# A change to a kernel

A Trainium2 kernel in Tile. Each change is traced through the code before it is run; then its result is given, and at the end why.

## The inputs

From the reference program:

~~~python
kernel_name = 'mk_adj_resnorm_d4_adj_64_5ce835'
~~~

The reference program's inputs, by name, type and shape:

~~~text
x: float32 [3327, 64]
adj: float32 [3327, 3327]
L0_gnn_t: float32 [1]
L1_gnn_att_W: float32 [128, 1]
L1_gnn_att_b: float32 [1]
L2_gnn_W: float32 [2, 128, 64]
L3_gnn_weight: float32 [64, 64]
L3_gnn_bias: float32 [64]
~~~

## The kernel

This version passes the check below. Parts that the changes do not touch are left out, as marked.

~~~python
from contextlib import ExitStack
import numpy as np
import concourse.bass as bass
import concourse.tile as tile
from concourse import mybir
from concourse.masks import make_identity
from concourse._compat import with_exitstack
F32 = mybir.dt.float32
BF16 = mybir.dt.bfloat16
I16 = mybir.dt.int16
I32 = mybir.dt.int32
AF = mybir.ActivationFunctionType
ALU = mybir.AluOpType
AX = mybir.AxisListType
PSUM = bass.MemoryType.PSUM
P = 128
N = 3327
NB = 26
NP = NB * P
D = 64
CW = 416
HALF = NP // 2
NBH = NB // 2
def slot(jb):
    return 2 * (jb % NBH) + jb // NBH
CPH = HALF // CW
QW = NP // 4
CPQ = QW // CW
EARLY = 4
LATE = 2
UNDER_WAY = 4
LN_EPS = 1e-5
MIN_NORM = 1e-15
ATANH_MAX = float(np.float32(1.0 - 1e-7))
# ... lines 35 to 38 left out
MIN_VAR = 1e-6
LOG_NORM = float(np.arctanh(np.float64(ATANH_MAX)))
CUBIC_LEAD = -0.4082944518361063
CUBIC_ROOT = -1.39229596292
CUBIC_SHIFT = 0.0453813261445
CUBIC_REST = 1.75705840270866
NEIGH = 100
GROUP = 3
# ... lines 47 to 52 stand in the diff
    tc: tile.TileContext,
    x_in: bass.AP,
    adjT: bass.AP,
    att_w: bass.AP,
    att_b: bass.AP,
    w2: bass.AP,
    w3: bass.AP,
    b3: bass.AP,
    out: bass.AP,
):
    nc = tc.nc
    const = ctx.enter_context(tc.tile_pool(name="const", bufs=1))
    small = ctx.enter_context(tc.tile_pool(name="small", bufs=2))
    xpool = ctx.enter_context(tc.tile_pool(name="xpool", bufs=2))
    early = ctx.enter_context(tc.tile_pool(name="early", bufs=1))
    dram = ctx.enter_context(tc.tile_pool(name="dram", bufs=1, space=bass.MemoryType.DRAM))
    x0 = xpool.tile([P, NB, D], F32, tag="x", name="x0")
    for h, queue in enumerate((nc.sync, nc.scalar)):
        queue.dma_start(
            x0[:, h::2, :], x_in[h * HALF : (h + 1) * HALF].rearrange("(c p) d -> p c d", p=P)
        )
    ident = const.tile([P, P], F32, name="ident")
    make_identity(nc, ident)
    lj = const.tile([P, NB, D], F32, name="lj")
    in_order = ExitStack()
    in_order.enter_context(
        tc.manual_schedule(
            engines={
                mybir.EngineType.PE, mybir.EngineType.Activation, mybir.EngineType.DVE,
                mybir.EngineType.Pool, mybir.EngineType.SP,
# ... lines 83 to 85 left out
    ones = const.tile([P, 1], F32, name="ones")
    nc.vector.memset(ones, 1.0)
    attw_dg = const.tile([P, 4], F32, name="attw_dg")
    nc.vector.memset(attw_dg, 0.0)
    attb_sb = const.tile([P, 1], F32, name="attb_sb")
# ... lines 91 to 96 left out
    nc.sync.dma_start(attb_sb, att_b.partition_broadcast(P))
    warm = const.tile([P, 1], F32, name="warm_r")
    nc.scalar.activation(warm, ones, AF.Sqrt)
    kept = {}
    for jb in range(NB - 1, NB - EARLY - 1, -1):
        kept[jb] = early.tile([P, NP], F32, name=f"kept_{jb}")
    def keep(blocks):
        for jb in blocks:
# ... lines 105 to 111 stand in the diff
    nc.gpsimd.memset(b3_sb, 0.0)
    attw_sb = const.tile([D, 2], F32, name="attw_sb")
    with nc.allow_non_contiguous_dma(reason="two short columns"):
        for h in range(2):
            rows = slice(h * D, (h + 1) * D)
            nc.sync.dma_start(
                w2_dg[rows, :, rows], w2.rearrange("k (t p) d -> p (k t) d", p=D)
            )
            nc.sync.dma_start(w3_dg[rows, rows], w3)
        nc.sync.dma_start(b3_sb[:D, :], b3.rearrange("(d o) -> d o", o=1))
        nc.sync.dma_start(attw_sb, att_w.rearrange("(t d) o -> d (t o)", d=D))
    real = const.tile([P, NB], F32, name="real")
# ... lines 124 to 127 left out
    )
    tri_f = const.tile([P, P], F32, name="tri_f")
    nc.gpsimd.memset(tri_f, -STEP)
    nc.gpsimd.affine_select(
        out=tri_f, in_=tri_f, compare_op=ALU.is_gt, fill=0.0, base=0,
        pattern=[[-1, P]], channel_multiplier=1,
    )
    nc.gpsimd.affine_select(
# ... lines 136 to 142 stand in the diff
        nc.vector.memset(center[rows, rows], -1.0 / D)
    nc.vector.tensor_tensor(center, center, ident, ALU.add)
    center_4 = center.unsqueeze(1).to_broadcast([P, 4, P])
    center2 = const.tile([P, D], F32, name="center2")
    nc.vector.tensor_tensor(center2, center[:, :D], center[:, D:], ALU.add)
    all_m = const.tile([P, P + 2], F32, name="all_m")
    nc.vector.tensor_copy(all_m[:, :P], ident)
    nc.vector.tensor_copy(all_m[:, P:], ident[:, D - 1 :: D])
    for h in range(2):
        rows, last = slice(h * D, (h + 1) * D), slice((h + 1) * D - 1, (h + 1) * D)
        nc.vector.tensor_scalar(all_m[rows, last], ident[rows, last], -1.0, None, ALU.add)
    but_last = const.tile([P, 2], F32, name="but_last")
# ... lines 155 to 157 left out
    tri = const.tile([P, P], BF16, name="tri")
    rest = const.tile([P, P], BF16, name="rest")
    def block(pool, jb, **kw):
        at = pool.tile([P, NP], F32, **kw)
        nc.sync.dma_start(at, adjT[jb * P : (jb + 1) * P, :])
        return at
    fours = [(g, min(4, NBH - g)) for g in range(0, NBH, 4)]
    threes = [(g, min(3, NBH - g)) for g in range(0, NBH, 3)]
    def bc(v, width=D):
        return v.unsqueeze(2).to_broadcast([P, NB, width])
    def stat(tag):
        return small.tile([P, NB], F32, tag=tag, name=tag)
    def dot(nat, a, b, tag):
        prod = nat.tile([P, NB, D], F32, tag="prod", name=f"prod_{tag}")
        if a is b:
            nc.scalar.activation(prod, a, AF.Square)
# ... lines 174 to 176 left out
        nc.vector.tensor_reduce(r, prod, axis=AX.X, op=ALU.add)
# ... lines 178 to 189 left out
    def layernorm(nat, h, xn):
        mean = stat("ln_mean")
        nc.vector.tensor_reduce(mean, h, axis=AX.X, op=ALU.add)
        nc.vector.tensor_scalar(mean, mean, 1.0 / D, None, ALU.mult)
        nc.vector.tensor_tensor(h, h, bc(mean), ALU.subtract)
        var = dot(nat, h, h, "ln_var")
        nc.vector.tensor_scalar(var, var, 1.0 / D, LN_EPS, ALU.mult, ALU.add)
        nc.vector.tensor_tensor(xn, h, bc(rsqrt(var, "ln")), ALU.mult)
    def to_columns(ps, src, width, dst, name):
        for g in range(0, NB, 4):
            n = min(4, NB - g)
            pt = ps.tile([P, 4 * P], F32, tag="pt", name=f"pt_{name}_{g}")
            for c in range(n):
                nc.tensor.transpose(pt[:width, c * P : (c + 1) * P], src[:, slot(g + c), :], ident)
            copy = nc.vector.tensor_copy if (g // 4) % 2 else nc.scalar.copy
            copy(dst[:width, g * P : (g + n) * P], pt[:width, : n * P])
    def by_half(v):
        return v.rearrange("p (n h) d -> p n h d", h=2)
    def stack_columns(ps, src, dst, name):
        pairs = by_half(src)
        for g in range(0, NBH, 4):
            n = min(4, NBH - g)
            pt = ps.tile([P, 4 * P], F32, tag="pt", name=f"pt_{name}_{g}")
            for c in range(n):
                nc.tensor.transpose(
                    pt[:, c * P : (c + 1) * P],
                    pairs[:, g + c].rearrange("p h d -> p (h d)"),
                    ident,
                )
            copy = nc.vector.tensor_copy if (g // 4) % 2 else nc.scalar.copy
            copy(dst[:, g * P : (g + n) * P], pt[:, : n * P])
    def to_rows(ps, src, width, name):
        per = 512 // width
        for g, n in ((0, 7), (7, 6), (13, 7), (20, 6)):
            pt = ps.tile([P, per, width], F32, tag="pr", name=f"pr_{name}_{g}")
            for c in range(n):
                nc.tensor.transpose(
                    pt[:, c, :], src[:width, (g + c) * P : (g + c + 1) * P], ident[:width, :width]
                )
            yield g, n, pt[:, :n, :]
    def layer_3_constants():
        nc.gpsimd.tensor_copy(tri, tri_f)
        nc.gpsimd.tensor_scalar(rest, tri_f, -1.0, -STEP, ALU.mult, ALU.add)
        nc.gpsimd.tensor_scalar(w3_dg, w3_dg, float(2**27), None, ALU.mult)
    @with_exitstack
    def layers(ctx, x2, kept, ready, ahead_ctx, strm):
        cols = ctx.enter_context(tc.tile_pool(name="cols", bufs=2, reuse_waits="tile"))
        more_ctx = ExitStack()
        more = more_ctx.enter_context(tc.tile_pool(name="more", bufs=2, reuse_waits="tile"))
        l3m = None
        in_order = ctx.enter_context(ExitStack())
        in_order.enter_context(tc.manual_schedule(engines={mybir.EngineType.PE}))
        steps = [(h, jb) for h in range(2) for jb in range(NB - 1, -1, -1)]
        mask, ws = {}, {}
        def masks(q):
            nonlocal l3m
            if l3m is None:
                more_ctx.close()
                l3m = ctx.enter_context(
                    tc.tile_pool(name="l3m", bufs=AHEAD + 3, reuse_waits="tile")
                )
            if q >= len(steps):
                return
            h, jb = steps[q]
            half = slice(h * HALF, (h + 1) * HALF)
            if jb in kept:
                at = kept[jb][:, half]
            else:
                at = l3w.tile([P, HALF], F32, tag="ah", bufs=4, name=f"ah_{h}_{jb}")
                nc.sync.dma_start(at, adjT[jb * P : (jb + 1) * P, half])
            mask[q] = l3m.tile([P, HALF], BF16, tag="mask", name=f"mask_{h}_{jb}")
            nc.vector.tensor_scalar(mask[q], at, 0.0, None, ALU.not_equal)
        groups = fours
        def to_stack(ps, src, dst, g, n, copy, name):
            pt = ps.tile([P, 4 * P], F32, tag="pt", name=f"pt_{name}_{g}")
            for c in range(n):
                nc.tensor.transpose(
                    pt[:, c * P : (c + 1) * P],
                    by_half(src)[:, g + c].rearrange("p h d -> p (h d)"), ident,
                )
            copy(dst[:, g * P : (g + n) * P], pt[:, : n * P])
        def node_products(ps, hT, w, g, n, name):
            pt = ps.tile([P, 4, 2, D], F32, tag="pn", name=f"pn_{name}_{g}")
            for c in range(n):
                nc.tensor.matmul(
                    pt[:, c].rearrange("p h d -> p (h d)"),
                    hT[:, (g + c) * P : (g + c + 1) * P], w, start=True, stop=True,
# ... lines 277 to 294 stand in the diff
                groups = fours if k else threes
                def top(i, copy=nc.vector.tensor_copy):
                    g, n = groups[i]
                    pn = node_products(l2p, hT, w2_dg[:, 2 * k, :], g, n, f"l2_{k}")
                    copy(by_half(hw)[:, g : g + n], pn)
                def bottom(c):
                    nc.tensor.matmul(
                        acc[c], w2_dg[:, 2 * k + 1, :], hT[:, c * CW : (c + 1) * CW],
                        start=c not in begun, stop=False, skip_group_check=True,
                    )
                    begun.add(c)
                def add(c, jb, last=False):
                    for h in range(2):
                        o = h * HALF + c * CW
                        nc.tensor.matmul(
                            acc[c][h * D : (h + 1) * D, :], hw[:, slot(jb), :],
                            blocks[jb][:, o : o + CW], start=c not in begun, stop=last,
                            skip_group_check=True,
# ... lines 313 to 322 stand in the diff
                    turned(0)
                    turned(1)
                    top(0, nc.scalar.copy)
                    turned(2)
                    top(1)
                    for c in range(CPH):
                        add(c, order[0])
                    turned(3)
                    top(2)
                    turned(4)
                    top(3)
                    for c in range(CPH):
                        add(c, order[1])
# ... lines 336 to 341 stand in the diff
                else:
                    top(0)
                    bottom(0)
                    bottom(1)
                    top(1)
                    bottom(2)
                    for c in range(CPH - 1):
                        add(c, order[0])
                    top(2)
                    bottom(CPH - 1)
                    add(CPH - 1, order[0])
# ... lines 353 to 355 left out
                for i, jb in enumerate(order):
                    if jb not in blocks:
                        if len(seen) % (UNDER_WAY + 2) < 2 and (k == 0 or len(seen) < 2):
                            blocks[jb] = held[jb] = block(more, jb, tag="bt", name=f"bt_l2_{k}_{jb}")
                        else:
                            blocks[jb] = block(strm, jb, tag="at", name=f"at_l2_{k}_{jb}")
                        seen[jb] = blocks[jb]
                    for c in range(CPH):
                        add(c, jb)
# ... lines 365 to 374 stand in the diff
        def count(c, mat, q, start):
            for e in range(2):
                of = slice((2 * c + e) * CW, (2 * c + e + 1) * CW)
                nc.tensor.matmul(
# ... lines 379 to 397 stand in the diff
            first = steps[q + 1][1] == NB - 1
            if not first:
                count(c, rest, q, False)
            count(c, tri, q + 1, first)
        def rsqrt_of(v, w):
            nc.vector.tensor_scalar(v, v, 1.0 / D, LN_EPS, ALU.mult, ALU.add)
            return rsqrt(v, "ln", w)
        def spread(v, n):
            return v.unsqueeze(2).to_broadcast([P, n, D])
        ahead_ctx.close()
        kept = {jb: at for jb, at in kept.items() if jb >= NB - EARLY}
        l3n = ctx.enter_context(tc.tile_pool(name="l3n", bufs=1, reuse_waits="tile"))
# ... lines 410 to 492 stand in the diff
        acc, later = {}, []
        def acc_tile(name):
            return l3a.tile([P, 2, 512], F32, tag="acc", name=name)
        def products(q, c):
            h, jb = steps[q]
            first, last = jb == NB - 1, jb == 0
            if first:
                acc[h, c] = acc_tile(f"acc3_{h}_{c}")[:, :, :CW]
            def high(q, c):
                for e in range(2):
                    nc.tensor.matmul(
                        acc[h, c][:, e, :], s12[:, slot(jb)].rearrange("p t d -> p (t d)"),
                        ws[q, c][:, e, :], start=first, stop=last,
                    )
            later.append((q, c))
            if not last:
                high(q, c)
            if c and (len(later) == 2 * GROUP or last):
                for ql, cl in later:
                    for e in range(2):
                        nc.tensor.matmul(
                            acc[h, cl][e * D : (e + 1) * D, e, :], s3[:, slot(steps[ql][1]), :],
                            ws[ql, cl][:, e, :], start=False, stop=False,
                        )
                later.clear()
                if last:
                    high(q, 0)
                    high(q, 1)
        def sums_out(h):
            accT = cols.tile([P, HALF], F32, tag="hT", name=f"accT_{h}")
            to = [
                accT[:, 2 * c * CW : 2 * (c + 1) * CW].rearrange("p (e k) -> p e k", e=2)
                for c in range(2)
            ]
            nc.scalar.activation(to[0], acc[h, 0], AF.Identity, bias=b3_sb)
            nc.vector.tensor_scalar(to[1], acc[h, 1], b3_sb, None, ALU.add)
            return accT
        def half_out(h, accT):
            pr = acc_tile(f"pr_o_{h}").rearrange("p e k -> p (e k)")[:, : NBH * D]
            pr = pr.rearrange("p (n d) -> p n d", d=D)
            xh, hh, sh = (by_half(t)[:, :, h] for t in (x3, hid, sq))
            for b in range(NBH):
                nc.tensor.matmul(
                    pr[:, b, :], accT[:, b * P : (b + 1) * P], center2, start=True, stop=True
                )
            v = small.tile([P, NBH], F32, tag="v_out", name=f"v_out_{h}")
            parts = (slice(0, 8), slice(8, NBH))
            yield
            for s in parts:
                nc.vector.tensor_tensor(hh[:, s], pr[:, s], xh[:, s], ALU.add)
                nc.scalar.activation(sh[:, s], hh[:, s], AF.Square)
            yield
            for s in parts:
                nc.vector.tensor_reduce(v[:, s], sh[:, s], axis=AX.X, op=ALU.add)
            yield
            r = rsqrt_of(v, NBH)
            yield
            for s in parts:
                nc.vector.tensor_tensor(
                    hh[:, s], hh[:, s], spread(r[:, s], s.stop - s.start), ALU.mult
                )
                o = h * HALF
                last = min(s.stop, (N - o) // P)
                nc.sync.dma_start(
                    out[o + s.start * P : o + last * P].rearrange("(c p) d -> p c d", p=P),
                    hh[:, s.start : last],
                )
                if last < s.stop:
# ... lines 561 to 582 stand in the diff
        def l1_stat(name):
            return l1.tile([P, NB], F32, name=name)
        aa, g1, ga, xn, rxn, gs, gs2, gk, lpn = (
            l1_stat(name) for name in ("aa", "g1", "ga", "xn", "rxn", "gs", "gs2", "gk", "lpn")
        )
        s, inv_s, gas, dl, al, xf, lf, rb = (
            l1_stat(name) for name in ("s", "inv_s", "gas", "dl", "al", "xf", "lf", "rb")
        )
# ... lines 591 to 593 left out
        flag = l1.tile([1, 1], I32, name="flag")
        xc = xpool.tile([P, NB, D], F32, tag="x", name="xc")
        vec, sca = nc.vector.tensor_tensor, nc.vector.tensor_scalar
        stt = nc.vector.scalar_tensor_tensor
        with tc.tile_pool(name="l1a", bufs=1) as l1a, tc.tile_pool(
            name="l1ap", bufs=1, space=PSUM
        ) as l1ap:
            v = l1a.tile([P, NB], F32, name="v")
            sums = l1a.tile([P, NB], F32, name="sums")
            sq = l1a.tile([P, NB, D], F32, name="sq_c")
            xT = l1a.tile([P, HALF], F32, name="xT_0")
            idle = l1ap.tile([P, 4 * P], F32, name="idle")
            for _ in range(3):
                nc.tensor.matmul(idle, ident, center_4, start=True, stop=True)
            pw = l1ap.tile([P, 4], F32, name="pw")
            attw_c = l1a.tile([P, 4], F32, name="attw_c")
            halves = (slice(0, None, 2), slice(1, None, 2))
            for h in halves:
                nc.vector.tensor_reduce(sums[:, h], x0[:, h, :], axis=AX.X, op=ALU.add)
            for h in halves:
                stt(
                    xc[:, h, :], sums[:, h].unsqueeze(2).to_broadcast([P, NBH, D]), -1.0 / D,
                    x0[:, h, :], op0=ALU.mult, op1=ALU.add,
                )
            for h, c in zip(halves, (x0, xc)):
                nc.gpsimd.tensor_tensor(
                    lj[:, h, : D - 1], c[:, h, : D - 1],
                    c[:, h, D - 1 : D].to_broadcast([P, NBH, D - 1]), ALU.subtract,
                )
            pr = l1ap.tile([P, NBH, 2, 2], F32, name="pr")
            turned = []
            for i, g in enumerate(range(0, NBH, 4)):
                n = min(4, NBH - g)
                pt = l1ap.tile([P, 4 * P], F32, tag="pt", bufs=4, name=f"pt_x_{g}")
                for k in range(n):
                    nc.tensor.transpose(
                        pt[:, k * P : (k + 1) * P],
                        by_half(x0)[:, g + k].rearrange("p h d -> p (h d)"), ident,
                    )
                if i == 1:
                    nc.tensor.matmul(pw, center, attw_dg, start=True, stop=True)
                    nc.scalar.copy(attw_c, pw)
                    for h in halves:
                        nc.scalar.activation(sq[:, h, :], xc[:, h, :], AF.Square)
                nc.scalar.copy(xT[:, g * P : (g + n) * P], pt[:, : n * P])
                turned.append((g, n))
            for h in halves:
                nc.vector.tensor_reduce(v[:, h], sq[:, h, :], axis=AX.X, op=ALU.add)
            sca(vq[:, 1], v, 0.81 / D, LN_EPS, ALU.mult, ALU.add)
            sca(vq[:, 0], v, MIN_VAR, None, ALU.max)
            sca(vq[:, 2], v, 0.81 / D - 0.81, LN_EPS, ALU.mult, ALU.add)
# ... lines 645 to 684 left out
        def near_sphere(mT, xm, sq_e, t_e):
            with tc.tile_pool(name="n1", bufs=1, reuse_waits="tile") as n1, tc.tile_pool(
                name="n1w", bufs=2, reuse_waits="tile"
            ) as n1w, tc.tile_pool(
                name="n1c", bufs=1, space=PSUM, reuse_waits="tile"
            ) as n1c, ExitStack() as pairs:
                first_ps = ExitStack()
                n1p = first_ps.enter_context(
                    tc.tile_pool(name="n1p", bufs=1, space=PSUM, reuse_waits="tile")
# ... lines 694 to 713 left out
                    at = n1w.tile([P, 2, 2 * CW], F32, tag="at", bufs=4, name=f"at1_{cp}_{jb}")
# ... lines 715 to 718 left out
                us, pqs, a_s, accs, copies, sums = {}, {}, {}, {}, [], []
                def attention(pair):
                    if pair >= len(tiles) // 2:
                        return
                    cp, jb, _ = tiles[2 * pair]
                    at, sl = load(cp, jb), slot(jb)
# ... lines 725 to 740 left out
                def products(t):
                    if t >= len(tiles):
                        return
                    cp, jb, ci = tiles[t]
                    ch = 2 * cp + ci
                    of = slice(jb % NBH * P, (jb % NBH + 1) * P)
                    pq = n1q.tile([P, 2, 512], F32, tag="pq", name=f"pq_{t}")[:, :, :CW]
                    for h in range(2):
                        rows = slice(h * D, (h + 1) * D)
                        nc.tensor.matmul(
                            pq[:, h, :], ljT[h != jb // NBH][rows, of],
                            riT[rows, ch * CW : (ch + 1) * CW], start=True, stop=True,
                        )
                    pqs[t] = pq
# ... lines 755 to 790 left out
                def left(pt, b, n):
                    for k in range(n):
                        sl = slot(b + k)
# ... lines 794 to 837 left out
                def made(pt, make, b, n):
                    dst, src = make(pt, b, n)
                    def copy(to=nc.scalar.copy):
                        to(dst, src)
                        if make is right and b < 9:
                            change_over(b, n)
                    return copy
                def rows_of_i(first, last):
                    sl = slice(2 * first, 2 * last)
# ... lines 847 to 851 left out
                def rows_of_sums(jb):
                    sl = slot(jb)
# ... lines 854 to 863 left out
                with tc.manual_schedule(
                    engines={
# ... lines 866 to 868 left out
                ):
                    copy = nc.vector.tensor_copy
# ... lines 871 to 898 left out
                    n1q = pairs.enter_context(
                        tc.tile_pool(name="n1q", bufs=3, space=PSUM, reuse_waits="tile")
# ... lines 901 to 951 left out
        def near_end(mT, xm, sq_e, t_e, x2):
            mul, add, sub = ALU.mult, ALU.add, ALU.subtract
            with tc.tile_pool(name="l1e", bufs=1) as l1e, tc.tile_pool(
                name="l1t", bufs=1, space=PSUM
            ) as l1t, tc.tile_pool(name="l1m", bufs=5, space=PSUM) as l1m:
# ... lines 957 to 968 left out
                def both(a, scalar, b, tag, op0, op1):
# ... lines 970 to 972 left out
                in_order = tc.manual_schedule(
                    engines={mybir.EngineType.PE, mybir.EngineType.Activation, mybir.EngineType.DVE}
# ... lines 975 to 1012 left out
                for g, n in threes[2:]:
                    sl = slice(2 * g, 2 * (g + n))
# ... lines 1015 to 1108 left out
        def any_norm(m, x1):
            keep((NB - 3, NB - 4))
            vec(x1, xc, bc(s), ALU.mult)
            with tc.tile_pool(name="g0", bufs=1) as g0:
# ... lines 1113 to 1123 left out
            pn = stat("pn")
# ... lines 1125 to 1132 left out
            with tc.tile_pool(name="g1", bufs=1) as gp:
# ... lines 1134 to 1144 left out
                with tc.tile_pool(name="g1a", bufs=1) as ga_, tc.tile_pool(
                    name="g1ap", bufs=2, space=PSUM
                ) as gap:
# ... lines 1148 to 1166 left out
                    pr = gap.tile([P, NB], F32, tag="prj", name="prj")
# ... lines 1168 to 1173 left out
                with tc.tile_pool(name="g1w", bufs=1) as gw, tc.tile_pool(
                    name="g1acc", bufs=1, space=PSUM
                ) as gacc, tc.tile_pool(name="g1p", bufs=2, space=PSUM) as gpp:
                    for q in range(NP // CW):
                        of = slice(q * CW, (q + 1) * CW)
                        acc = gacc.tile([D + 1, CW], F32, tag="acc", name=f"accg_{q}")
                        for jb in range(NB):
                            k = f"{q}_{jb}"
                            at = gw.tile([P, CW], F32, tag="at", bufs=2, name=f"atg_{k}")
# ... lines 1183 to 1226 left out
                        nc.vector.tensor_copy(mT[:, of], acc)
                with tc.tile_pool(name="g1t", bufs=2, space=PSUM) as gt:
                    for i, (g, n, pt) in enumerate(to_rows(gt, mT, D + 1, "m")):
                        copy = nc.vector.tensor_copy if i % 2 else nc.scalar.copy
                        copy(m[:, slot(g) : slot(g) + 2 * n - 1 : 2, :], pt)
        def any_end(m, x1, x2):
            with tc.tile_pool(name="l1e", bufs=1) as l1e:
# ... lines 1234 to 1243 left out
                nc.vector.tensor_tensor(u, u, tmp, ALU.subtract)
# ... lines 1245 to 1271 left out
                nc.vector.tensor_scalar(pf, rsqrt(on2, "on"), MAX_NORM, 1.0, ALU.mult, ALU.min)
                nc.vector.tensor_tensor(u, u, bc(pf), ALU.mult)
                nc.vector.tensor_tensor(u, u, x1, ALU.add)
                layernorm(l1e, u, x2)
        def blocks_ahead(arm):
            ahead_ctx = arm.enter_context(ExitStack())
            late = ahead_ctx.enter_context(
                tc.tile_pool(name="late", bufs=1, side="right", reuse_waits="tile")
            )
            strm = ahead_ctx.enter_context(
                tc.tile_pool(name="strm", bufs=UNDER_WAY, side="right", reuse_waits="tile")
            )
            all_kept, ready = dict(kept), {}
            for jb in range(UNDER_WAY):
                ready[jb] = block(strm, jb, tag="at", name=f"at_l2_0_{jb}")
            for jb in range(NB - EARLY - LATE, NB - EARLY):
                all_kept[jb] = block(late, jb, name=f"kept_{jb}")
            return all_kept, ready, ahead_ctx, strm
        n_below = nc.values_load(flag[0:1, 0:1])
        with tc.If(n_below == 0) as norms:
            with ExitStack() as arm:
                x2 = xpool.tile([P, NB, D], F32, tag="x", name="x2")
                with tc.tile_pool(name="n1m", bufs=1) as n1m:
                    mT = n1m.tile([P, HALF], F32, name="mT")
                    sq_e = n1m.tile([P, 12, D], F32, name="sq_e")
                    t_e = n1m.tile([P, 12], F32, name="t_e")
                    xm = x2.rearrange("p n d -> p (n d)")[:, : 3 * CW]
                    near_sphere(mT, xm, sq_e, t_e)
                    blocks = blocks_ahead(arm)
                    near_end(mT, xm, sq_e, t_e, x2)
                layers(x2, *blocks)
        with norms.Else():
            with ExitStack() as arm:
                x1 = xc
                x2 = xpool.tile([P, NB, D], F32, tag="x", name="x2_any")
                with tc.tile_pool(name="g1m", bufs=1) as g1m:
                    m = g1m.tile([P, NB, D + 1], F32, name="m")
                    any_norm(m, x1)
                    layer_3_constants()
                    blocks = blocks_ahead(arm)
                    any_end(m, x1, x2)
                layers(x2, *blocks)
def kernel(x, adj, L0_gnn_t, L1_gnn_att_W, L1_gnn_att_b, L2_gnn_W, L3_gnn_weight, L3_gnn_bias):
    import concourse.bacc as bacc
    from concourse.bass_utils import run_bass_kernel_spmd
    xp = np.zeros((NP, D), np.float32)
    xp[:N] = np.asarray(x)
    adjT = np.zeros((NP, NP), np.float32)
    adjT[:N, :N] = np.asarray(adj).T
    arrays = {
        "in_x": xp,
        "in_adjT": adjT,
        "in_att_w": np.ascontiguousarray(L1_gnn_att_W),
# ... lines 1325 to 1339 left out
~~~

## The check

Each version is built for the chip and then run in the instruction-level simulator with its race detector on. The run must end, and the outputs must be finite and agree with the reference within bounds. A version can fail by a data race, a semaphore race, a deadlock, NaN or inf, wrong values, a read of memory that it has not written, or a refusal by the build. The simulator fills memory that was never written with NaN and refuses most reads of bytes that still belong to an earlier tile. Tile gives a tile its slot at its first write; tiles of one tag take their slots in the order in which the code first writes them, while other ready work may be reordered; a deadlock over slots is found when the kernel is built. The race detector takes semaphore waits and drains, with what follows from them, as order. Queue order serves between TensorE's matmuls and transposes, except in the row-tile case below; on another engine it does not order a compute instruction's write after an earlier compute instruction's read, whatever the distance. It also counts as data races, when nothing orders them, two engines on one PSUM bank and 32-partition quadrant, reads included; two matmuls from different row tiles of one tiling mode into one bank and quadrant; and two Pool instructions in which different Q7 cores both read or both write the same 16 partitions, the cores being counted from each operand's start partition. A wait on an engine's compute instruction covers its earlier compute instructions. Most reads of SBUF or PSUM bytes last written under another tensor's name are refused, padding included.

## Change 1, to the kernel above

~~~diff
--- before.py
+++ after.py
@@ -47,6 +47,8 @@
 LEAD = 3
 AHEAD = 3
 STEP = float(2**7)
+ROOT_BITS = float(0x5F375A86)
+ROOT_FACTOR = -0.0263671875
 @with_exitstack
 def kernel_body(
     ctx: ExitStack,
@@ -105,7 +107,8 @@
             nc.sync.dma_start(kept[jb], adjT[jb * P : (jb + 1) * P, :])
     keep((NB - 1, NB - 2))
     w2_dg = const.tile([P, 4, P], F32, name="w2_dg")
-    w3_dg = const.tile([P, P], F32, name="w3_dg")
+    both_m = const.tile([P, 2 * P], F32, name="both_m")
+    w3_dg = both_m[:, P:]
     b3_sb = const.tile([P, 1], F32, name="b3_sb")
     nc.gpsimd.memset(w2_dg, 0.0)
     nc.gpsimd.memset(w3_dg, 0.0)
@@ -136,7 +139,7 @@
         out=tri_f, in_=tri_f, compare_op=ALU.not_equal, fill=NEIGH * STEP, base=0,
         pattern=[[-1, P]], channel_multiplier=1,
     )
-    center = const.tile([P, P], F32, name="center")
+    center = both_m[:, :P]
     nc.vector.memset(center, 0.0)
     for h in range(2):
         rows = slice(h * D, (h + 1) * D)
@@ -277,18 +280,21 @@
                 )
             return pt[:, :n]
         x3 = xpool.tile([P, NB, D], F32, tag="x", name="x3")
-        hT = cols.tile([P, HALF], F32, tag="hT", name="hT_0")
-        with tc.tile_pool(
-            name="l2p", bufs=2, space=PSUM, reuse_waits="tile"
-        ) as l2p, tc.tile_pool(
-            name="l2a", bufs=CPH, space=PSUM, reuse_waits="tile"
-        ) as l2a, tc.manual_schedule(
-            engines={mybir.EngineType.DVE, mybir.EngineType.Activation}
-        ):
+        x2T = x3.rearrange("p n d -> p (n d)")
+        hT = x2T
+        l3c = ctx.enter_context(
+            tc.tile_pool(name="l3c", bufs=1, space=PSUM, reuse_waits="tile")
+        )
+        cnt = [l3c.tile([P, 2, 512], F32, name=f"cnt_{c}")[:, :, :CW] for c in range(2)]
+        acc = [cnt[c // 2][:, c % 2, :] for c in range(CPH)]
+        pinned = ctx.enter_context(ExitStack())
+        pinned.enter_context(
+            tc.manual_schedule(engines={mybir.EngineType.DVE, mybir.EngineType.Activation})
+        )
+        with tc.tile_pool(name="l2p", bufs=2, space=PSUM, reuse_waits="tile") as l2p:
             for k in range(2):
                 hw = lj
                 nxt = cols.tile([P, HALF], F32, tag="hT", name=f"hT_{k + 1}")
-                acc = [l2a.tile([P, CW], F32, tag="acc", name=f"acc2_{k}_{c}") for c in range(CPH)]
                 begun = set()
                 def turned(i):
                     to_stack(l2p, x2, hT, *groups[i], nc.scalar.copy, "x2")
@@ -313,10 +319,14 @@
                         )
                     begun.add(c)
                 stay = list(kept)
+                if k:
+                    stay.sort(key=lambda jb: jb >= NB - EARLY)
+                n_end = 3 if k else 2
+                stay, end = stay[:-n_end], stay[-n_end:]
                 others = [jb for jb in range(NB) if jb not in kept and jb not in ready]
-                share = -(-len(others) // (len(stay) - 2))
+                share = -(-len(others) // len(stay))
                 order = list(ready)
-                for i, jb in enumerate(stay[:-2]):
+                for i, jb in enumerate(stay):
                     order += [jb] + others[i * share : (i + 1) * share]
                 blocks = {**ready, **kept}
                 if k == 0:
@@ -336,6 +346,9 @@
                     top(4)
                     for c in range(CPH):
                         bottom(c)
+                    pw = l2p.tile([P, 4 * P], F32, tag="pt", name="pw_3")[:, :P]
+                    nc.tensor.matmul(pw, center, w3_dg, start=True, stop=True)
+                    nc.scalar.copy(w3_dg, pw)
                     warm_t = small.tile([P, 1], F32, tag="warm", name="warm_t")
                     nc.scalar.activation(warm_t, ones, AF.Tanh)
                     order = order[2:]
@@ -365,10 +378,14 @@
                     if k and jb in held and len(held) == 2:
                         for q in range(AHEAD + 3):
                             masks(q)
-                for c in range(CPH) if k == 0 else reversed(range(CPH)):
-                    for jb in stay[-2:]:
-                        add(c, jb, jb == stay[-1])
+                def chunk_end(c):
+                    for jb in end:
+                        add(c, jb, jb == end[-1])
                     nc.scalar.activation(nxt[:, c * CW : (c + 1) * CW], acc[c], AF.Tanh)
+                if k:
+                    break
+                for c in range(CPH):
+                    chunk_end(c)
                 last = sorted(list(seen)[-UNDER_WAY - 2 :], key=lambda jb: jb not in held)
                 ready = {jb: seen[jb] for jb in last}
                 hT = nxt
@@ -379,19 +396,18 @@
                     cnt[c][:, e, :], mat, mask[q][:, of], start=start,
                     stop=(mat is tri), skip_group_check=True,
                 )
-        def read(q):
+        def read(c, q, vector):
             if q >= len(steps):
                 return
             h, jb = steps[q]
-            for c in range(2):
-                w = l3w.tile(
-                    [P, 2, CW], BF16, tag=f"w{c}", bufs=LEAD + GROUP + 2, name=f"w_{h}_{jb}_{c}"
-                )
-                if c:
-                    nc.vector.tensor_scalar(w.bitcast(I16), cnt[c], 0.0, None, ALU.max)
-                else:
-                    nc.scalar.activation(w.bitcast(I16), cnt[c], AF.Relu)
-                ws[q, c] = w
+            w = l3w.tile(
+                [P, 2, CW], BF16, tag=f"w{c}", bufs=LEAD + GROUP + 2, name=f"w_{h}_{jb}_{c}"
+            )
+            if vector:
+                nc.vector.tensor_scalar(w.bitcast(I16), cnt[c], 0.0, None, ALU.max)
+            else:
+                nc.scalar.activation(w.bitcast(I16), cnt[c], AF.Relu)
+            ws[q, c] = w
         def advance(c, q):
             if q + 1 >= len(steps):
                 return
@@ -410,83 +426,126 @@
         hid = l3n.tile([P, NB, D], F32, name="hid")
         sq = l3n.tile([P, NB, D], F32, name="sq")
         var = stat("l_var")
-        xT = cols.tile([P, HALF], F32, tag="hT", name="xT_3")
         s12 = l3n.tile([P, NB, 2, D], BF16, name="s12")
         s3 = l3n.tile([P, NB, D], BF16, name="s3")
         rr = lj
         l3w = ctx.enter_context(tc.tile_pool(name="l3w", bufs=2, reuse_waits="tile"))
-        l3c = ctx.enter_context(
-            tc.tile_pool(name="l3c", bufs=1, space=PSUM, reuse_waits="tile")
-        )
-        cnt = [l3c.tile([P, 2, 512], F32, name=f"cnt_{c}")[:, :, :CW] for c in range(2)]
-        with tc.tile_pool(name="l3t", bufs=4, space=PSUM, reuse_waits="tile") as l3t:
-            def ps(name):
-                return l3t.tile([P, 4 * P], F32, tag="ps", name=name)
-            def residual(g, n):
-                pr = ps(f"pr_h2_{g}")
-                for c in range(n):
-                    nc.tensor.matmul(
-                        pr[:, c * P : (c + 1) * P], hT[:, (g + c) * P : (g + c + 1) * P], center,
-                        start=True, stop=True,
-                    )
-                sl = slice(2 * g, 2 * (g + n))
-                nc.vector.tensor_tensor(
-                    hid[:, sl], pr[:, : n * P].rearrange("p (n d) -> p n d", d=D), x2[:, sl], ALU.add
+        y_all, e_all, p_all = (l3n.tile([P, NB], F32, name=f"root_{k}") for k in "yep")
+        parts = ((10, 3), (7, 3), (4, 3), (0, 4))
+        A, B, C, E = range(4)
+        both = {}
+        def slots(i):
+            g, n = parts[i]
+            return slice(2 * g, 2 * (g + n))
+        def halves(t):
+            return t.rearrange("p (n h) d -> p n h d", h=2)
+        def with_x2(c):
+            of = slice(c * CW, (c + 1) * CW)
+            nc.vector.tensor_tensor(nxt[:, of], nxt[:, of], x2T[:, of], ALU.add)
+        def finish(l3t, i):
+            g, n = parts[i]
+            pt = l3t.tile([P, 4, 2 * P], F32, tag="both", name=f"both_{i}")
+            for k in range(n):
+                nc.tensor.matmul(
+                    pt[:, k, :], nxt[:, (g + k) * P : (g + k + 1) * P], both_m,
+                    start=True, stop=True,
                 )
-                nc.scalar.activation(sq[:, sl], hid[:, sl], AF.Square)
-                nc.vector.tensor_reduce(var[:, sl], sq[:, sl], axis=AX.X, op=ALU.add)
-            def scaled(part):
-                sl = slice(2 * part[-1][0], 2 * (part[0][0] + part[0][1]))
-                r = rsqrt_of(var[:, sl], sl.stop - sl.start)
-                for g, n in part:
-                    s = slice(2 * g, 2 * (g + n))
-                    o = s.start - sl.start
-                    nc.vector.tensor_tensor(
-                        x3[:, s], hid[:, s], spread(r[:, o : o + 2 * n], 2 * n), ALU.mult
-                    )
-            def turned(g, n, copy):
-                pt = ps(f"pt_x3_{g}")
-                for c in range(n):
-                    nc.tensor.transpose(
-                        pt[:, c * P : (c + 1) * P],
-                        by_half(x3)[:, g + c].rearrange("p h d -> p (h d)"), ident,
-                    )
-                copy(xT[:, g * P : (g + n) * P], pt[:, : n * P])
-            def factor(g, n):
-                pn = ps(f"pn_l3_{g}")
-                for c in range(n):
-                    nc.tensor.matmul(
-                        pn[:, c * P : (c + 1) * P], xT[:, (g + c) * P : (g + c + 1) * P], w3_dg,
-                        start=True, stop=True,
-                    )
-                pn = pn[:, : n * P].rearrange("p (n d) -> p n d", d=D)
-                sl = slice(2 * g, 2 * (g + n))
-                nc.scalar.copy(s12[:, sl, 0, :], pn)
-                nc.vector.tensor_tensor(rr[:, sl], pn, s12[:, sl, 0, :], ALU.subtract)
-                nc.scalar.copy(s12[:, sl, 1, :], rr[:, sl])
-                nc.gpsimd.tensor_tensor(s3[:, sl], rr[:, sl], s12[:, sl, 1, :], ALU.subtract)
-            def counts(q):
-                read(q)
-                for c in range(2):
-                    advance(c, q)
-            last, second = fours[:1:-1], fours[1::-1]
-            for g, n in last + second:
-                residual(g, n)
-            scaled(last)
-            scaled(second)
-            for c in range(2):
-                count(c, tri, 0, True)
-            counts(0)
-            turned(*last[0], nc.scalar.copy)
-            turned(*last[1], nc.vector.tensor_copy)
-            counts(1)
-            factor(*last[0])
-            factor(*last[1])
-            turned(*second[0], nc.scalar.copy)
-            turned(*second[1], nc.vector.tensor_copy)
-            counts(2)
-            factor(*second[0])
-            factor(*second[1])
+            both[i] = [
+                pt[:, :n, o : o + P].rearrange("p n (h d) -> p n h d", h=2) for o in (0, P)
+            ]
+        def squares(i):
+            nc.scalar.activation(halves(sq[:, slots(i)]), both[i][0], AF.Square, scale=0.125)
+        def sums(i):
+            nc.vector.tensor_reduce(var[:, slots(i)], sq[:, slots(i)], axis=AX.X, op=ALU.add)
+        def roots(sl):
+            v, y, t, p = (t[:, sl] for t in (var, y_all, e_all, p_all))
+            tt, stt = nc.vector.tensor_tensor, nc.vector.scalar_tensor_tensor
+            nc.vector.tensor_scalar(v, v, LN_EPS, None, ALU.add)
+            nc.vector.tensor_scalar(
+                y.bitcast(I32), v.bitcast(I32), -0.5, ROOT_BITS, ALU.mult, ALU.add
+            )
+            tt(t, v, y, ALU.mult)
+            tt(t, t, y, ALU.mult)
+            stt(p, t, -10.0 / 3.0, t, op0=ALU.add, op1=ALU.mult)
+            stt(y, p, 5.0, y, op0=ALU.add, op1=ALU.mult)
+            tt(t, v, y, ALU.mult)
+            tt(t, t, y, ALU.mult)
+            stt(y, t, -3.0 / 0.140625, y, op0=ALU.add, op1=ALU.mult)
+        def scaled(i, src, dst):
+            n = parts[i][1]
+            r = halves(y_all[:, slots(i)].unsqueeze(2).to_broadcast([P, 2 * n, D]))
+            nc.vector.scalar_tensor_tensor(
+                halves(dst[:, slots(i)]), src, ROOT_FACTOR, r, op0=ALU.mult, op1=ALU.mult
+            )
+        def factor(i):
+            scaled(i, both[i][1], rr)
+        def x3_of(i):
+            scaled(i, both[i][0], x3)
+        def x3_later(i):
+            scaled(i, halves(x3[:, slots(i)]), x3)
+        def hid_out(i):
+            nc.scalar.copy(halves(x3[:, slots(i)]), both[i][0])
+        def first_part(i):
+            nc.scalar.copy(s12[:, slots(i), 0, :], rr[:, slots(i)])
+        def rest_of(i):
+            sl = slots(i)
+            nc.vector.tensor_tensor(rr[:, sl], rr[:, sl], s12[:, sl, 0, :], ALU.subtract)
+        def other_parts(i):
+            sl = slots(i)
+            nc.scalar.copy(s12[:, sl, 1, :], rr[:, sl])
+            nc.gpsimd.tensor_tensor(s3[:, sl], rr[:, sl], s12[:, sl, 1, :], ALU.subtract)
+        with tc.tile_pool(name="l3t", bufs=2, space=PSUM, reuse_waits="tile") as l3t:
+            chunk_end(3)
+            with_x2(3)
+            chunk_end(2)
+            with_x2(2)
+            finish(l3t, A)
+            squares(A)
+            chunk_end(1)
+            sums(A)
+            roots(slots(A))
+            factor(A)
+            with_x2(1)
+            finish(l3t, B)
+            squares(B)
+            x3_of(A)
+            sums(B)
+            first_part(A)
+            count(1, tri, 0, True)
+            read(1, 0, False)
+            rest_of(A)
+            chunk_end(0)
+            roots(slots(B))
+            with_x2(0)
+            other_parts(A)
+            finish(l3t, C)
+            count(0, tri, 0, True)
+            advance(1, 0)
+            squares(C)
+            read(0, 0, False)
+            factor(B)
+            x3_of(B)
+            first_part(B)
+            sums(C)
+            finish(l3t, E)
+            hid_out(C)
+            advance(0, 0)
+            rest_of(B)
+            read(1, 1, True)
+            squares(E)
+            hid_out(E)
+            advance(1, 1)
+            read(0, 1, False)
+            other_parts(B)
+            sums(E)
+            advance(0, 1)
+            roots(slice(0, 2 * sum(parts[C])))
+            read(1, 2, False)
+            advance(1, 2)
+            read(0, 2, False)
+            advance(0, 2)
+            factor(C)
+            factor(E)
         l3a = ctx.enter_context(
             tc.tile_pool(name="l3a", bufs=2, space=PSUM, reuse_waits="tile")
         )
@@ -561,22 +620,30 @@
                     nc.sync.dma_start(out[o + last * P :], hh[: N - o - last * P, last])
                 yield
         first_out = None
-        with tc.manual_schedule(engines={mybir.EngineType.DVE, mybir.EngineType.Activation}):
-            for q in range(LEAD, len(steps) + LEAD + 1):
-                read(q)
-                masks(q + AHEAD)
-                p = q - LEAD if q < NB + LEAD else q - LEAD - 1
-                for c in range(2):
-                    if q < len(steps):
-                        advance(c, q)
-                    if q != NB + LEAD:
-                        products(p, c)
-                if q == NB + LEAD - 1:
-                    accT = sums_out(0)
-                if q == NB + LEAD:
-                    first_out = half_out(0, accT)
-                if first_out is not None:
-                    next(first_out, None)
+        with_step = {
+            LEAD: lambda: (first_part(C), rest_of(C), other_parts(C)),
+            LEAD + 1: lambda: (first_part(E), rest_of(E), other_parts(E)),
+            LEAD + 2: lambda: x3_later(C),
+            LEAD + 3: lambda: x3_later(E),
+        }
+        for q in range(LEAD, len(steps) + LEAD + 1):
+            read(0, q, False)
+            read(1, q, True)
+            if q == NB + LEAD:
+                accT = sums_out(0)
+            masks(q + AHEAD)
+            with_step.pop(q, lambda: None)()
+            p = q - LEAD if q < NB + LEAD else q - LEAD - 1
+            for c in range(2):
+                if q < len(steps):
+                    advance(c, q)
+                if q != NB + LEAD:
+                    products(p, c)
+            if q == NB + LEAD:
+                first_out = half_out(0, accT)
+            if first_out is not None:
+                next(first_out, None)
+        pinned.close()
         for _ in half_out(1, sums_out(1)):
             pass
     with tc.tile_pool(name="l1", bufs=1) as l1:
~~~

### Trace

1. The diff, hunk by hunk.
 - Two constants are added, `ROOT_BITS` and `ROOT_FACTOR`.
 - `w3_dg` and `center` become the right and left halves of one SBUF tile `both_m` [128, 256].
 - In layer 2, `hT` for k = 0 becomes `x2T`, a view of `x3`. The pool `l2a` goes, `l3c` opens earlier, and `acc[c]` becomes a bank of `cnt[c // 2]`.
 - `stay` is split into `stay` and `end`, with three end blocks when k = 1.
 - A product `pw` of `center` and `w3_dg` overwrites `w3_dg`.
 - `chunk_end` is defined, and k = 1 leaves by `break` before calling it.
 - `read` takes one `c` and an engine choice.
 - The layer-3 preparation is rewritten in parts A, B, C, E, with `chunk_end(3..0)` interleaved and `rr = lj` kept.
 - The main loop gains `with_step` and `pinned.close()`.

2. `both_m`: are all bytes written before use? `nc.gpsimd.memset(w3_dg, 0.0)` covers columns 128 to 255 and `nc.vector.memset(center, 0.0)` covers 0 to 127, both under the name `both_m`. The weight DMAs and the identity add follow. Every later user takes a slice of the same tile, so tracking sees one tensor. This closes.

3. `pw`: `nc.tensor.matmul(pw, center, w3_dg, ...)` reads `w3_dg`, then `nc.scalar.copy(w3_dg, pw)` overwrites it. The copy depends on the matmul through `pw`, so the read has ended. `center` is symmetric (identity minus 1/64 per block), so the product is the centred weight. Output N = 128 fits a bank. Nothing here fails.

4. PSUM banks. `cnt` is two tiles of 4 KiB per partition, four banks. `l2p` has tags `pt` and `pn`, two buffers of one bank each, four banks. The sum is 8. After `l2p` closes, `l3t` holds two `both` tiles of 4 × 256 fp32 = 4 KiB, again four banks; `l3a` later takes the same four. The count fits exactly.

5. `acc` reuse across k. With CW = 416 and HALF = 1664, CPH is 4, and `acc[c]` lies in bank c of `cnt`. For k = 1 a new `begun` makes the first matmul of each chunk start again; `bottom(c)` covers all four quadrants, which per the Trainium skill's PSUM page clears the bank's bits there. The k = 0 Tanh read `acc[c]` under the same tile name, so the overwrite waits for it. `count(1, tri, 0, True)` comes after `chunk_end(3)` and `chunk_end(2)`, the users of `cnt[1]`; `count(0, ...)` comes after `chunk_end(0)`. This is in order.

6. `x2T` inside `x3`: does `x3` get overwritten before `with_x2` has read it? `x3_of(A)` writes slots 20 to 25, columns 1280 to 1663, all in chunk 3, after `with_x2(3)`. `x3_of(B)` writes columns 896 to 1279, chunks 2 and 3, both read by then. `hid_out(C)` writes 512 to 895, chunks 1 and 2, also read. `hid_out(E)` writes 0 to 511 after `with_x2(0)`. The aliasing of `x3` closes.

7. The blocks used after the `break`. `kept` has keys 25, 24, 23, 22 from `early`, then 20, 21 from `late`. For k = 1 the sort puts `jb >= 22` last: `stay` = [20, 21, 25, 24, 23, 22]. With `n_end` = 3, `end` = [24, 23, 22]. Those are `early` tiles, still alive after `ahead_ctx.close()`. The `adj` operand is sound.

8. The other operand of those deferred adds. `add` uses `hw[:, slot(jb), :]` as stationary, and `hw = lj`. The new code also keeps `rr = lj`. Does anything write `rr` between the `break` and the last `chunk_end`? The order is `chunk_end(3)`, `chunk_end(2)`, `finish(l3t, A)`, `squares(A)`, `chunk_end(1)`, `sums(A)`, `roots(...)`, `factor(A)`, and only after several more lines `chunk_end(0)`. `factor(A)` is `scaled(i, both[i][1], rr)`, a write of `rr[:, slots(A)]`. With `parts[0]` = (10, 3), `slots` gives 20 to 26, exclusive.
 The deferred reads: `slot(24)` = 2·11 + 1 = 23, `slot(23)` = 2·10 + 1 = 21, `slot(22)` = 2·9 + 1 = 19. Slots 23 and 21 lie in 20 to 25. `rest_of(A)` writes them a second time, before `chunk_end(0)`.

9. Could the reads of `chunk_end(0)` take the old values? They are traced after both writes to `lj`, so they are read-after-write dependencies and Tile makes the matmuls wait for the new data. The old layer-2 products for blocks 23 and 24 no longer exist. Chunks 3, 2 and 1 are traced before `factor(A)`, and the write waits for their reads; only chunk 0 is hit. No race arises: the accesses are ordered, in an order that gives the wrong data. The former code ran all adds before any write to `rr`, and that separation has gone.

10. Size of the effect. After `factor(A)` and `rest_of(A)` the slots hold the residual of layer-3 products scaled by 2^27, less their bf16 part, thus far above layer-2 magnitudes. Chunk 0 covers columns 0 to 415 of both halves, 832 nodes. Blocks 23 and 24 are rows 2944 to 3199, all real nodes. Any of the 832 with a neighbour there gets a large sum, and Tanh saturates it to about ±1. Values stay finite, and `x3` and the outputs are wrong.

11. The remaining places. The root: a bit guess, then y(t² − 10t/3 + 5), which tends to 8/3 of the inverse root; then t = 64/9 and t − 21.33 = −14.22, giving −37.93, times −0.02637 = 1.0. `both` has two buffers: `finish` for C follows `factor(A)` and `x3_of(A)`; for E it follows those of B. Masks for the first six steps use blocks 25 to 20, all kept, so `l3w` is not needed early. `read` keeps one writer per `w` tile. No earlier failure appears here.

12. Forecast: the build and ordering look sound, and the fault certain on every schedule is the overwrite of `lj` slots 21 and 23 by `factor(A)` before `chunk_end(0)` reads them as `hw`. Finite wrong values are expected.

Verdict before the run: it gives wrong values (chance of passing: 7 in 100).

### Result

The version deadlocked.

~~~text
DeadlockException: Deadlock detected!
Tile x3_2108 (needed by I-2124, InstTensorCopy from kernel.py::273) is waiting for a slot of tag 'x' of pool 'xpool' (bufs=2); all of that tag's slots are held by x2_265, xc_159.
Tile at_l2_0_6_2235 (needed by I-2236, InstDMACopy from kernel.py::165) is waiting for a slot of tag 'at' of pool 'strm' (bufs=4); all of that tag's slots are held by at_l2_0_0_1896, at_l2_0_1_1898, at_l2_0_2_1900, at_l2_0_3_1902.
Tile bt_l2_0_10_2283 (needed by I-2284, InstDMACopy from kernel.py::165) is waiting for a slot of tag 'bt' of pool 'more' (bufs=2); all of that tag's slots are held by bt_l2_0_4_2215, bt_l2_0_5_2225.
If the tiles on a line above must be live at the same time, raise bufs= for their tag or give some of them another tag.
  line 1403, in kernel: with tile.TileContext(nc) as tc:
~~~

## Trying a fix

`x3_2108` waits on tag `x`: `bufs=2`, held by `x2_265` and `xc_159`. Formerly `x3` was first written by `scaled`, after `residual` had finished with `x2`. `x2T = x3.rearrange(...)` and `hT = x2T` make the first `turned(0)` copy write `x3` while `x2` still feeds later transposes. `xc` very likely stays held because `norms.Else()` names it as `x1`. Three tiles need two slots. The `at` line (four) and `bt` line (two) follow, their adds being behind those copies. The transposed copy needs other storage: tag `hT` of `cols` has two slots, and `hT_0` lives beside `hT_1`, then `hT_2`, without added space. Step 8's overwrite of `lj` has the same root, storage claimed before its readers end, so `rr` needs storage idle until `half_out`: `hid`.

~~~diff
--- before.py
+++ after.py
@@ -281,5 +281,5 @@
             return pt[:, :n]
         x3 = xpool.tile([P, NB, D], F32, tag="x", name="x3")
-        x2T = x3.rearrange("p n d -> p (n d)")
+        x2T = cols.tile([P, HALF], F32, tag="hT", name="hT_0")
         hT = x2T
         l3c = ctx.enter_context(
@@ -429,5 +429,5 @@
         s12 = l3n.tile([P, NB, 2, D], BF16, name="s12")
         s3 = l3n.tile([P, NB, D], BF16, name="s3")
-        rr = lj
+        rr = hid
         l3w = ctx.enter_context(tc.tile_pool(name="l3w", bufs=2, reuse_waits="tile"))
         y_all, e_all, p_all = (l3n.tile([P, NB], F32, name=f"root_{k}") for k in "yep")
~~~

`x2` is last read by the transposes, so `x3_of(A)` can take its slot. `hT_2` is first written at `chunk_end(3)`, after every read of `hT_1`, while `hT_0` keeps the other slot: two suffice. `hid` is unused until the half outputs, so `hw` stays intact for `chunk_end(0)`, and no pool grows. The remaining risk is a fault hidden by the deadlock, in the new root, the pinned order or a left-out line; passing is more likely than not. Chance of passing: 76 in 100.

The patched version passed the check.

The run confirms that the two edits together build and pass; the patched version was not run on a chip. It does not test `rr = hid` alone, nor show why `xc` stays held, which the try took as likely. The patch cures the fault for the check. It gives up the home of `x2T` in `x3` and that of `rr` in `lj`; `with_x2` and `both_m` stay. A third buffer in `xpool` is another place, its space untested.

## Why change 1 failed

The rule, from the language's first-write slots and the message: a tile that is first written while its tag's other tiles are live needs a slot of its own. Before the change, the reads of `x2` by `residual` stood ahead of the first write of `x3`, so one slot could come free.

After it, the release of `x2` needs all five `turned` transposes. They need `pt` slots (`bufs=2`), which are freed by the blocked copy itself and by the Activation copies behind it in the pinned order. That closes the circle.

On a chip. The build stops while the instructions are being ordered, so no program exists and nothing reaches a chip.

The trace in hindsight. Step 6 went wrong. It asked only whether bytes of `x3` are overwritten before `with_x2` reads them, and ended "The aliasing of `x3` closes"; step 12 then said that "the build and ordering look sound". No step counted the slots of tag `x`. The printed lines gave the count: `xpool` has `bufs=2`, `x2` is the source of the transposes whose results are copied into `hT`, and `x1 = xc` stands in the `norms.Else()` arm. The removed code showed what freed a slot: all `residual` calls before `scaled`.

Steps 8 and 9 named a second fault, and the recount holds: slots 20 to 25 include 23 and 21. No run showed it, since the build stopped first. The patched version does not have it, because `rr = hid` moves those writes off `lj`. The magnitude in step 10 was not run either.

To carry over. When a change moves a tile's first write earlier, count the tiles of its tag still live at that write, and check whether the one that used to free a slot must still be read by work queued behind that write.
